# A change to a kernel

A Trainium2 kernel in raw Bass. Each change is traced through the code before it is run; then its result is given, and at the end why.

## The inputs

From the reference program:

~~~python
kernel_name = 'mk_sandwich_d1_jaxref_r8_7fdab2'
_drawn_inputs = setup_inputs
def setup_inputs(seed: int=0):
    np.random.seed(seed)
    _w = jnp.asarray
    def _L0_attn_setup():
        import jax, jax.numpy as jnp
        import numpy as np
        B, T, C, R = (8, 128, 128, 64)
        EPS = 1e-05
        key = jax.random.key(seed)
        ks = jax.random.split(key, 8)
        x = jax.random.normal(ks[0], (B, T, C), dtype=jnp.float32)
        W_attn = jax.random.normal(ks[1], (3 * C, C), dtype=jnp.float32) * 0.02
        W_proj = jax.random.normal(ks[2], (C, C), dtype=jnp.float32) * 0.02
        lora_attn_A = jax.random.normal(ks[3], (C, R), dtype=jnp.float32) * 0.02
        lora_attn_B = jax.random.normal(ks[4], (R, 3 * C), dtype=jnp.float32) * 0.02
        lora_proj_A = jax.random.normal(ks[5], (C, R), dtype=jnp.float32) * 0.02
        lora_proj_B = jax.random.normal(ks[6], (R, C), dtype=jnp.float32) * 0.02
        bn_gamma = jnp.ones((3 * C,), dtype=jnp.float32)
        bn_beta = jnp.zeros((3 * C,), dtype=jnp.float32)
        return {'x': x, 'W_attn': W_attn, 'W_proj': W_proj, 'lora_attn_A': lora_attn_A, 'lora_attn_B': lora_attn_B, 'lora_proj_A': lora_proj_A, 'lora_proj_B': lora_proj_B, 'bn_gamma': bn_gamma, 'bn_beta': bn_beta}
    _L0_attn_in = _L0_attn_setup()
    def _L0_ffn_setup():
        import jax, jax.numpy as jnp
        import numpy as np
        E = 16
        F_C = 2.0
        D = 128
        I = 4 * D
        IS = 2 * D
        B, S = (4, 128)
        key = jax.random.key(seed)
        ks = jax.random.split(key, 8)
        w = 0.02
        return {'hidden_states': jax.random.normal(ks[0], (B, S, D), dtype=jnp.float32), 'gate_w': jax.random.normal(ks[1], (E, D), dtype=jnp.float32) * w, 'Wg': jax.random.normal(ks[2], (E, I, D), dtype=jnp.float32) * w, 'Wu': jax.random.normal(ks[3], (E, I, D), dtype=jnp.float32) * w, 'Wd': jax.random.normal(ks[4], (E, D, I), dtype=jnp.float32) * w, 'Sg': jax.random.normal(ks[5], (IS, D), dtype=jnp.float32) * w, 'Su': jax.random.normal(ks[6], (IS, D), dtype=jnp.float32) * w, 'Sd': jax.random.normal(ks[7], (D, IS), dtype=jnp.float32) * w}
    _L0_ffn_in = _L0_ffn_setup()
    _d = {'L0_attn_x': _L0_attn_in['x'], 'L0_attn_W_attn': _L0_attn_in['W_attn'], 'L0_attn_W_proj': _L0_attn_in['W_proj'], 'L0_attn_lora_attn_A': _L0_attn_in['lora_attn_A'], 'L0_attn_lora_attn_B': _L0_attn_in['lora_attn_B'], 'L0_attn_lora_proj_A': _L0_attn_in['lora_proj_A'], 'L0_attn_lora_proj_B': _L0_attn_in['lora_proj_B'], 'L0_attn_bn_gamma': _L0_attn_in['bn_gamma'], 'L0_attn_bn_beta': _L0_attn_in['bn_beta'], 'L0_ffn_gate_w': _L0_ffn_in['gate_w'], 'L0_ffn_Wg': _L0_ffn_in['Wg'], 'L0_ffn_Wu': _L0_ffn_in['Wu'], 'L0_ffn_Wd': _L0_ffn_in['Wd'], 'L0_ffn_Sg': _L0_ffn_in['Sg'], 'L0_ffn_Su': _L0_ffn_in['Su'], 'L0_ffn_Sd': _L0_ffn_in['Sd']}
    _x0 = _d['L0_attn_x']
    _d['L0_attn_x'] = jax.random.normal(jax.random.fold_in(jax.random.key(seed), 1), (16, 256, 128), dtype=_x0.dtype)
    del _x0
    return _d
def setup_inputs(seed=0):
    import zlib
    import numpy as np
    out = dict(_drawn_inputs(seed))
    spreads = {'L0_attn_bn_gamma': (1.0, 0.2), 'L0_attn_bn_beta': (0.0, 0.1)}
    factors = {}
    for name, (base, spread) in spreads.items():
        noise = np.random.default_rng([zlib.crc32(name.encode()), seed]).standard_normal(out[name].shape)
        drawn = base * np.exp(spread * noise) if base else spread * noise
        out[name] = jnp.asarray(drawn.astype(out[name].dtype))
    for name, factor in factors.items():
        out[name] = (out[name] * factor).astype(out[name].dtype)
    return out
~~~

## The kernel

This version passes the check below. Parts that the changes do not touch are left out, as marked.

~~~python
from contextlib import ExitStack
import concourse.bass as bass
from concourse import mybir
F32 = mybir.dt.float32
BF16 = mybir.dt.bfloat16
F16 = mybir.dt.float16
I32 = mybir.dt.int32
ALU = mybir.AluOpType
ACT = mybir.ActivationFunctionType
AX = mybir.AxisListType.X
P = 128
EPS = 1e-5
MASKED = -1.0e30
ds = bass.ds
def pipeline(eng, body, steps, lo, hi, turn=2):
    for n in range(lo):
        body(n // turn, n % turn)
    with eng.Fori(lo // turn, hi // turn) as h:
        for k in range(turn):
            body(h, k)
    for n in range(hi, steps):
        body(n // turn, n % turn)
def stage(h, k, behind, count, turn=2):
    n = turn * h + k - behind
    if isinstance(n, int) and not 0 <= n < count:
        return None
    return n, h + (k - behind) // turn, (k - behind) % turn
def need(eng, semaphore, value):
    if not isinstance(value, int) or value > 0:
        eng.wait_ge(semaphore, value)
def build(nc, x, low_rank_in, attn_w_in, ffn_w_in, w_experts, out):
    TOK = x.shape[0]
    D = x.shape[1]
    NT = TOK // P
    B = TOK // 256
    R = low_rank_in.shape[0]
    E = w_experts.shape[0]
    CAP = TOK * 2 // E
    NS = CAP // P
    IC = w_experts.shape[2] // (3 * P)
    GU = 2 * IC * P
    SC = (ffn_w_in.shape[1] - E) // (3 * P)
    NG = TOK // 512
    NCH = TOK // P
    ROW = D + E
    DIGITS = 15
    FOUR_BIT = 21
    LEFT = (2 * DIGITS - 2 - FOUR_BIT) // 2 + 1
    UPPER = DIGITS - 8
    SIGNED = 3
    UP64 = 2.0 ** 64
    SCALE = float(D) ** -0.5
    W_UP = 64.0
    XB, OB, AHEAD, LOOKED = 5, 4, 5, 5
    assert D == P and CAP == 512 and E * 8 == P and NCH * E == 512 and NG * 2 == DIGITS + 1
    table = nc.dram_tensor("token_table", [TOK, ROW], F32, kind="Internal").ap()
    SHARES = ((0, 1), (2, 3), (4, 5), (6,), (7,), (8, 9), (10, 11), (12,), (14,), (13, 15))
    LAG = 5
    NPL = len(SHARES)
    planes = [nc.dram_tensor(f"ffn_plane{m}", [TOK, D], F32, kind="Internal").ap() for m in range(NPL)]
    def plane_of(n):
        return [m for m in range(NPL) if n in SHARES[m]][0]
    def opens(n):
        return n == SHARES[plane_of(n)][0]
    def written_before(n):
        share = SHARES[plane_of(n)]
        return share[share.index(n) - 1]
    def closing(m):
        return SHARES[m][-1]
    with ExitStack() as ctx:
        def sb(name, shape, dt=F32):
            return ctx.enter_context(nc.sbuf_tensor(name, shape, dt))
        def sem(name):
            return ctx.enter_context(nc.semaphore(name))
        bank = [ctx.enter_context(nc.psum_tensor(f"bank{i}", [P, 512], F32)) for i in range(8)]
        x_sb = sb("x_sb", [P, NT, D])
        xT = sb("xT", [P, TOK])
        ident = sb("ident", [P, P])
# ... lines 79 to 81 left out
        before = sb("before", [P, P], F16)
# ... lines 83 to 194 left out
        hsum = xn[:, :, :, :].rearrange("p g i d -> p (g i d)")[:, 0:TOK].rearrange("p (t d) -> p t d", d=D)
        arrived = [xT[:, :].rearrange("p (t d) -> p t d", d=D),
                   early[:, :, :].rearrange("p c n -> p (c n)").rearrange("p (t d) -> p t d", d=D)]
# ... lines 198 to 202 left out
        weight = sb("weight", [P, E, NS])
# ... lines 204 to 207 left out
        eo = sb("eo", [P, OB, NS, D])
# ... lines 209 to 278 left out
        plane_loaded = [[sem(f"plane_loaded{i}_{seg}") for seg in range(4)] for i in range(2)]
        plane_added = sem("plane_added")
# ... lines 281 to 298 left out
        kept = sem("kept")
# ... lines 300 to 303 left out
        eo_done = sem("eo_done")
        tail_done = sem("tail_done")
        tail_scaled = sem("tail_scaled")
        eo_scaled = sem("eo_scaled")
        scattered = [sem(f"scattered{i}") for i in range(OB)]
# ... lines 309 to 313 left out
        fin_normed = sem("fin_normed")
        fin_ready_pool = sem("fin_ready_pool")
        fin_ready_dve = sem("fin_ready_dve")
        stored = sem("stored")
        PER_MAX, PER_IDX = 2, 3
        PLACES = 4
        EARLY_ZEROS = 2
        FIRST, PER = 12, 3
        SOFT = ((0, 3 * NT // 4), (3 * NT // 4, NT))
        SOFT_STEP = B + 1
        ON_VECTOR = B - 3
        A_STEPS, A_LO, A_HI = B + 7, 8, B - 2
        def expert(n):
            return n if 0 <= n < E else None
        x_v = x.rearrange("(t q) d -> q t d", q=P)
        out_v = out.rearrange("(t q) d -> q t d", q=P)
        planes_v = [a.rearrange("(q t) d -> q t d", q=P) for a in planes]
        table_v = table.rearrange("(t q) r -> q t r", q=P)
        zeros = hid[:, 0, 0:2, :].rearrange("p c n -> p (c n)")
        TAIL = NPL - 3
        xg_flat = xg[:, :, :, :].rearrange("p k t r -> p (k t r)")
        late_place = [a.rearrange("p (t d) -> p t d", d=D)
                      for a in (w_gu[:, 0, :], w_gu[:, 1, :], xg_flat[:, 0:8 * D], xg_flat[:, 8 * D:16 * D])]
        last_place = hid[:, :, :, :].rearrange("p k c n -> p (k c n)").rearrange("p (t d) -> p t d", d=D)
        LAST = ((0, 4), (4, 12), (12, 20), (20, 28), (28, 32))
        LAST_LOADS = ((0, 4), (4, 12), (12, 20), (20, 32))
        ON_POOL = (0, 2, 3, 6, 7, 10)
        KEPT = 3
# ... lines 342 to 346 left out
        OUT_BANK = (5, 7, 5, 7, 1, 2, 3, 4)
        def quarters_of(step):
            mine = [((step - 3) // 4, (step - 3) % 4)] if 3 <= step < 3 + 4 * KEPT else []
            return mine + ([(KEPT, step - 13)] if step in (13, 14) else [])
        def normed(g, i, width):
            return xn[:, ds(g, 1), i, 0:width].rearrange("p a d -> p (a d)")
        block = ctx.enter_context(nc.Block())
        @block.sync
        def _(sp):
# ... lines 356 to 363 left out
            def zero(m, lo, hi):
                rows = planes[m].rearrange("(q r) d -> q (r d)", q=P).rearrange("q (b n) -> q b n", n=1024)
                sp.dma_start(rows[:, lo:hi, :], zeros.unsqueeze(1).to_broadcast([P, hi - lo, 1024])).then_inc(zeroed, 16)
            sp.wait_ge(zeros_set, 1)
            for m in range(EARLY_ZEROS):
                for b in range(2):
                    zero(m, 2 * b, 2 * b + 2)
            def load_now(n, k):
                need(sp, vals_done, n - 1)
                sp.dma_start(xT_now[:, k, :], xT[:, ds(256 * n, 256)]).then_inc(xT_now_loaded[k], 16)
            def body(h, k):
                if s := stage(h, k, -1, B):
                    load_now(s[0], s[2])
                if s := stage(h, k, 4, B):
                    n, _, kk = s
                    sp.wait_ge(xr_ready, n + 1)
                    sp.dma_start(table_v[:, ds(2 * n, 2), 0:D], xr[:, kk, :, :]).then_inc(xr_stored[kk], 16)
                if s := stage(h, k, 5, B):
                    n, _, kk = s
                    sp.wait_ge(xrT_ready, n + 1)
                    sp.dma_start(xT[:, ds(256 * n, 256)], xrT[:, kk, :]).then_inc(xrT_kept[kk], 16)
# ... lines 385 to 395 left out
                    zero(m, 2 * b, 2 * b + 2)
            def load_plane(m):
                n, k = closing(m), m % 2
                sp.wait_ge(scattered[n % OB], 16 * NS * (n // OB + 1))
                for seg in range(4):
                    t = slice(8 * seg, 8 * seg + 8)
                    if m == TAIL + 1:
                        sp.dma_start(late_place[seg], planes_v[m][:, t, :]).then_inc(late_loaded[seg], 16)
                        continue
                    if m >= 2:
                        sp.wait_ge(plane_added, 4 * (m - 2) + seg + 1)
                    sp.dma_start(arrived[k][:, t, :], planes_v[m][:, t, :]).then_inc(plane_loaded[k][seg], 16)
            for e in range(2, E + 1):
                if e < E:
                    sp.wait_ge(gu_hi_ready, e - 1)
                    sp.wait_ge(gu_lo_ready, e - 1)
                    sp.dma_start(w_gu[:, e % 2, :], w_experts[e, :, 0:GU]).then_inc(gu_loaded[e % 2], 16)
                if e > 2:
                    sp.wait_ge(eo_done, e - 2)
                    sp.dma_start(w_down[:, (e - 1) % 2, :], w_experts[e - 1, :, GU:]).then_inc(down_loaded[(e - 1) % 2], 16)
                for m in range(TAIL + 1):
                    if e == closing(m) + LAG + 2:
                        load_plane(m)
            for m in range(TAIL + 1):
                if closing(m) + LAG + 2 > E:
                    load_plane(m)
            sp.wait_ge(gu_hi_ready, E)
            sp.wait_ge(gu_lo_ready, E)
            sp.wait_ge(xg_turned, E)
            sp.wait_ge(kept, E)
            load_plane(TAIL + 1)
            sp.wait_ge(scattered[(E - 1) % OB], 16 * NS * (E // OB))
            for i, (lo, hi) in enumerate(LAST_LOADS):
                sp.dma_start(last_place[:, lo:hi, :], planes_v[NPL - 1][:, lo:hi, :]).then_inc(sum_loaded[i], 16)
            for g in range(NG):
                on_pool = sum(p < 2 * g + 2 for p in ON_POOL)
                sp.wait_ge(fin_ready_pool, on_pool)
                need(sp, fin_ready_dve, 2 * g + 2 - on_pool)
# ... lines 434 to 436 left out
        def _(pool):
            done = [0]
            def step(ins):
                done[0] += 1
                ins.then_inc(consts_step, 1)
                pool.wait_ge(consts_step, done[0])
            def diagonal(tile, value, base, fill_where=ALU.not_equal):
                return nc.gpsimd.affine_select(out=tile, in_=tile, compare_op=fill_where, fill=value, base=base,
                                               pattern=[[-1, tile.shape[-1]]], channel_multiplier=1)
# ... lines 446 to 455 left out
            def first(h, k):
                if s := stage(h, k, 0, NG):
                    g = s[0]
                    pool.wait_ge(ln1_var, g + 1)
                    need(pool, ln1_done_act, 2 * (g - 1))
                    nc.gpsimd.tensor_tensor(rstd[:, k, :], veps[:, k, :], neg_half[:, 0:4],
                                            ALU.pow).then_inc(ln1_rstd, 1)
# ... lines 463 to 535 left out
            def gather(n):
                k = n % XB
                pool.wait_ge(idx_step, PER_IDX * (n + 1))
                if n >= XB:
                    pool.wait_ge(xg_turned, n - XB + 1)
                    pool.wait_ge(kept, n - XB + 1)
                pool.sem_inc(pool_waited, 1)
                for t in range(NS):
                    nc.gpsimd.indirect_dma_start(
                        out=xg[:, k, t, :], out_offset=None, in_=table[:, :],
                        in_offset=bass.IndirectOffsetOnAxis(ap=idx[:, n, t:t + 1], axis=0)).then_inc(gathered[k], 16)
            def scatter(n):
                k = n % OB
                if n == 0:
                    pool.wait_ge(zeroed, 32 * NPL)
                if n % PLACES == 0:
                    pool.wait_ge(places_ready, n // PLACES + 1)
                if not opens(n):
                    w = written_before(n)
                    pool.wait_ge(scattered[w % OB], 16 * NS * (w // OB + 1))
                if n < E - 1:
                    pool.wait_ge(eo_scaled, n + 1)
                pool.sem_inc(pool_waited, 1)
                for t in range(NS):
                    if n == E - 1:
                        pool.wait_ge(tail_scaled, t + 1)
                    nc.gpsimd.indirect_dma_start(
                        out=planes[plane_of(n)][:, :],
                        out_offset=bass.IndirectOffsetOnAxis(ap=place[:, n, t:t + 1], axis=0),
                        in_=eo[:, k, t, :], in_offset=None,
                        compute_op=ALU.bypass if opens(n) else ALU.add).then_inc(scattered[k], 16)
            for b in range(2):
                pool.wait_ge(xr_stored[b], 16 * (B // 2))
            pool.wait_ge(score_stored, 16)
            for n in range(AHEAD):
                gather(n)
            for n in range(E):
                if n + AHEAD < E:
                    gather(n + AHEAD)
                scatter(n)
            def last_shift(n):
                lo, hi = LAST[n]
                pool.wait_ge(fin_var, n + 1)
                nc.gpsimd.tensor_tensor(fin_rstd[:, lo:hi], fin_veps[:, lo:hi], neg_half[:, 0:hi - lo],
                                        ALU.pow).then_inc(fin_pow, 1)
                nc.gpsimd.tensor_scalar(fin_minus[:, lo:hi], fin_mv[:, lo:hi, 0], -1.0, None, ALU.mult).then_inc(fin_pow, 1)
                pool.wait_ge(fin_pow, 2 * n + 2)
                nc.gpsimd.tensor_tensor(fin_less[:, lo:hi], fin_minus[:, lo:hi], fin_rstd[:, lo:hi],
                                        ALU.mult).then_inc(fin_shift, 1)
            def last_adds(n):
                lo, hi = LAST[n]
                for p in range(lo // 2, hi // 2):
                    if p in ON_POOL:
                        pool.wait_ge(fin_normed, 2 * p + 2)
                        t = slice(2 * p, 2 * p + 2)
                        nc.gpsimd.tensor_tensor(x_sb[:, t, :], x_sb[:, t, :], hsum[:, t, :],
                                                ALU.add).then_inc(fin_ready_pool, 1)
# ... lines 593 to 597 left out
        def _(pe):
            pe.wait_ge(consts_ready, 1)
            def prepare(part):
                if part == 0:
                    pe.wait_ge(attn_loaded, 16 * 2)
                    nc.tensor.matmul(bank[3][:, 0:384], ident[:, :], wa[:, :], start=True, stop=False)
                    nc.tensor.matmul(bank[3][:, 0:384], aat[:, :], ab[:, :], start=False, stop=True).then_inc(prep_pe, 1)
                    nc.tensor.matmul(bank[4][:, 0:D], ident[:, :], wp[:, :], start=True, stop=False)
                    nc.tensor.matmul(bank[4][:, 0:D], pat[:, :], pb[:, :], start=False, stop=True).then_inc(prep_pe, 1)
                elif part == 1:
                    pe.wait_ge(prep_act, 2)
# ... lines 609 to 611 left out
                    last.then_inc(prep_pe, 1)
                    nc.tensor.transpose(bank[6][:, 0:P], wmp[:, :], ident[:, :]).then_inc(prep_pe, 1)
                else:
                    pe.wait_ge(prep_act, 4)
# ... lines 616 to 724 left out
            def turn_queries(n):
                need(pe, z_copied, n)
                need(pe, xrT_ready, n - 6)
                nc.tensor.matmul(bank[0][:, 0:256], mix[:, :], xT[:, ds(256 * n, 256)],
                                 start=True, stop=True).then_inc(z_done, 1)
# ... lines 730 to 744 left out
            def out_quarter(g, j):
                pe.wait_ge(sh_hid, SC * (g + 1))
                if j == 0 and 2 <= g <= KEPT:
                    pe.wait_ge(sh_out_copied, g - 1)
                for c in range(SC):
                    last = nc.tensor.matmul(bank[OUT_BANK[g]][:, j * D:(j + 1) * D],
                                            shid_of[g][:, c, j * P:(j + 1) * P], sd[:, c, :],
                                            start=c == 0, stop=c == SC - 1)
                if j == 3:
                    last.then_inc(sh_out_done, 1)
            def out_quarters(g, lo, hi):
                for j in range(lo, hi):
                    out_quarter(g, j)
            def sum_counts(i):
                pe.wait_ge(counted, i + 1)
                if i >= SIGNED:
                    pe.wait_ge(counted_act, i - SIGNED + 1)
                nc.tensor.matmul(bank[6][:, 0:7], same_expert[:, :], count[:, :],
                                 start=True, stop=True).then_inc(counts_summed, 1)
# ... lines 764 to 803 left out
            def look_up(n):
                pe.wait_ge(started_ready, n + 1)
                if n >= 1:
                    pe.wait_ge(idx_step, PER_IDX * n)
                for t in range(NS):
                    last = nc.tensor.matmul(bank[0][:, t * 33:t * 33 + 33], started[:, n % 2, t * P:(t + 1) * P],
                                            rank_steps[:, n, :], start=True, stop=True)
                last.then_inc(looked_up, 1)
            def turn_tokens(n):
                k = n % XB
                pe.wait_ge(gathered[k], 16 * NS * (n // XB + 1))
                if n >= 1:
                    pe.wait_ge(xgT_lo_ready, n)
                for t in range(NS):
                    last = nc.tensor.transpose(bank[1][:, t * P:(t + 1) * P], xg[:, k, t, 0:D], ident[:, :])
                last.then_inc(xg_turned, 1)
            def product(dst, k, c):
                cols = slice(c * P, (c + 1) * P)
                nc.tensor.matmul(dst, w_gu_hi[:, k, cols], xgT_hi[:, k, :], start=True, stop=False)
                nc.tensor.matmul(dst, w_gu_hi[:, k, cols], xgT_lo[:, k, :], start=False, stop=False)
                return nc.tensor.matmul(dst, w_gu_lo[:, k, cols], xgT_hi[:, k, :], start=False, stop=True)
            def gate_up(n, c):
                if c == 0:
                    pe.wait_ge(gu_lo_ready, n + 1)
                    pe.wait_ge(gu_hi_ready, n + 1)
                    pe.wait_ge(xgT_hi_ready, n + 1)
                    pe.wait_ge(xgT_lo_ready, n + 1)
                need(pe, gelu_done, IC * n + c - 1)
                product(bank[2 + c % 2][:, :], n % 2, c).then_inc(gate_done, 1)
                need(pe, hid_done, IC * n + c - 1)
                product(bank[4 + c % 2][:, :], n % 2, IC + c).then_inc(up_done, 1)
            def down(n):
# ... lines 836 to 840 left out
                for t in range(NS):
# ... lines 842 to 845 left out
                    if tail:
                        last.then_inc(tail_done, 1)
                if not tail:
                    last.then_inc(eo_done, 1)
            look_up(0)
            out_quarters(4, 3, 4)
# ... lines 852 to 866 left out
            for n in range(E + 1):
# ... lines 868 to 877 left out
                if n + LOOKED < E:
                    look_up(n + LOOKED)
                if n < E:
                    gate_up(n, 3)
            pe.wait_ge(eo_scaled, E - 1)
            pe.wait_ge(tail_scaled, NS)
            def sum_tail(b):
                if b % 2 == 0:
                    pe.wait_ge(plane_loaded[TAIL % 2][b // 2], 16 * (TAIL // 2 + 1))
                nc.tensor.matmul(bank[b][:, :], ident[:, :], arrived[TAIL % 2][:, 4 * b:4 * b + 4, :],
                                 start=True, stop=False)
            def sum_running(b):
                if b % 2 == 0:
                    pe.wait_ge(plane_added, 4 * (TAIL - 1) + b // 2 + 1)
                nc.tensor.matmul(bank[b][:, :], ident[:, :], hsum[:, 4 * b:4 * b + 4, :], start=False, stop=False)
            def sum_late(b):
                if b % 2 == 0:
                    pe.wait_ge(late_loaded[b // 2], 16)
                nc.tensor.matmul(bank[b][:, :], ident[:, :], late_place[b // 2][:, b % 2 * 4:b % 2 * 4 + 4, :],
                                 start=False, stop=False)
            def sum_last(b):
                for i, (lo, hi) in enumerate(LAST_LOADS):
                    if lo == 4 * b:
                        pe.wait_ge(sum_loaded[i], 16)
                nc.tensor.matmul(bank[b][:, :], ident[:, :], last_place[:, 4 * b:4 * b + 4, :],
                                 start=False, stop=True).then_inc(summed, 1)
            for b in range(8):
                sum_tail(b)
            for b in range(8):
                sum_running(b)
            for b in range(4):
                sum_late(b)
            sum_last(0)
            for b in range(4, 8):
# ... lines 912 to 916 left out
        def _(act):
# ... lines 918 to 920 left out
            def prepare(part):
                if part == 0:
                    act.wait_ge(prep_pe, 2)
                    nc.scalar.activation(wm_raw[:, :], bank[3][:, 0:384], ACT.Copy).then_inc(prep_act, 1)
                    nc.scalar.activation(wmp[:, :], bank[4][:, 0:D], ACT.Copy).then_inc(prep_act, 1)
                elif part == 1:
                    act.wait_ge(prep_pe, 4)
                    nc.scalar.activation(wmT[:, :].rearrange("p (r k) -> p k r", k=3),
                                         bank[5][:, 0:384].rearrange("p (k r) -> p k r", k=3),
                                         ACT.Copy).then_inc(prep_act, 1)
                    nc.scalar.activation(wmpT[:, :], bank[6][:, 0:P], ACT.Copy).then_inc(prep_act, 1)
                else:
                    act.wait_ge(prep_pe, 6)
                    nc.scalar.activation(wn[:, :, :], bank[3][:, 0:384].rearrange("p (k r) -> p k r", k=3),
                                         ACT.Copy).then_inc(prep_act, 1)
                    nc.scalar.activation(p2T_raw[:, :], bank[4][:, 0:D], ACT.Copy).then_inc(prep_act, 1)
            def first_norm(h, k):
                if s := stage(h, k, 0, NG):
# ... lines 939 to 988 left out
            def soft_exponents(p):
                act.wait_ge(soft_dve[p], 2)
                lo, hi = SOFT[p]
                nc.scalar.activation(logit[:, lo:hi, :], logit[:, lo:hi, :], ACT.Exp).then_inc(soft_exp[p], 1)
            def copy_queries(n, k):
                act.wait_ge(z_done, n + 1)
                need(act, scores_done, n - 1)
                nc.scalar.activation(zT[:, k, :], bank[0][:, 0:256], ACT.Identity,
                                     bias=mix_bias[:, 0:1]).then_inc(z_copied, 1)
# ... lines 998 to 1005 left out
            def count_signs(i):
                k = i % 2
                act.wait_ge(search_step, FIRST + PER * i)
                nc.scalar.activation(below[:, :], cand[:, k, 3:4].bitcast(F32), ACT.Copy, scale=UP64).then_inc(below_ready, 1)
                act.wait_ge(below_ready, i - SIGNED + 1)
                nc.scalar.activation(signs[:, :], by_expert[:, :], ACT.Sign, bias=below[:, 0:1],
                                     scale=UP64 * (1.0 - 2.0 ** -24), accum_out=count[:, 2:3]).then_inc(counted_act, 1)
            def shared(g):
                for c in range(SC):
                    if SIGNED <= SC * g + c < DIGITS:
                        count_signs(SC * g + c)
                    act.wait_ge(sh_gate_done, SC * g + c + 1)
                    need(act, sh_hid, SC * (g - 1) + c + 1)
                    nc.scalar.activation(sgelu[:, c, :], bank[1 + c][:, :], ACT.Gelu).then_inc(sh_gelu, 1)
                    act.wait_ge(sh_up_done, SC * g + c + 1)
                    nc.scalar.activation(sup[:, c, :], bank[3 + c][:, :], ACT.Copy).then_inc(sh_up, 1)
                    for of, j in quarters_of(SC * g + c - 1):
                        if j == 3:
                            keep_out(of)
            def keep_out(g):
                act.wait_ge(sh_out_done, g + 1)
                nc.scalar.activation(hsum[:, 4 * g:4 * g + 4, :],
                                     bank[OUT_BANK[g]][:, :].rearrange("p (j d) -> p j d", d=D),
                                     ACT.Copy).then_inc(sh_out_copied, 1)
            for g in range(NG):
                shared(g)
            keep_out(KEPT)
            def weights_hi(n):
                k = n % 2
                act.wait_ge(gu_loaded[k], 16 * (n // 2 + 1))
                need(act, up_done, IC * (n - 1))
                nc.scalar.activation(w_gu_hi[:, k, :], w_gu[:, k, :], ACT.Copy, scale=W_UP).then_inc(gu_hi_ready, 1)
            def tokens_hi(n):
                act.wait_ge(xg_turned, n + 1)
                need(act, up_done, IC * (n - 1))
                nc.scalar.activation(xgT_hi[:, n % 2, :], bank[1][:, :], ACT.Copy).then_inc(xgT_hi_ready, 1)
            def gelus(n, c):
                act.wait_ge(gate_done, IC * n + c + 1)
                need(act, hid_done, IC * n + c - 1)
                nc.scalar.activation(gelu[:, c % 2, :], bank[2 + c % 2][:, :], ACT.Gelu,
                                     scale=1.0 / W_UP).then_inc(gelu_done, 1)
            weights_hi(0)
            act.wait_ge(consts_ready, 3)
            act.wait_ge(rank_pe, 3)
            nc.scalar.activation(rank_steps[:, :, 0:32], bank[0][:, :].rearrange("p (e j) -> p e j", j=32),
                                 ACT.Copy).then_inc(rank_act, 1)
            for g in range(KEPT + 1, NG):
                keep_out(g)
            tokens_hi(0)
            for n in range(E):
                gelus(n, 0)
                if n + 1 < E:
                    weights_hi(n + 1)
                gelus(n, 1)
                if n + 1 < E:
                    tokens_hi(n + 1)
                gelus(n, 2)
                gelus(n, 3)
            for n, (lo, hi) in enumerate(LAST):
                act.wait_ge(fin_shift, n + 1)
                for i in range(lo, hi):
                    nc.scalar.activation(hsum[:, i, :], bank[i // 4][:, i % 4 * D:i % 4 * D + D], ACT.Identity,
                                         bias=fin_less[:, i:i + 1], scale=fin_rstd[:, i:i + 1]).then_inc(fin_normed, 1)
        @block.vector
        def _(dve):
# ... lines 1071 to 1074 left out
            def stats(h, j, k):
# ... lines 1076 to 1087 left out
                dve.wait_ge(ln1_step, 2 + LN1 * (g + 1))
                nc.vector.tensor_scalar(veps[:, k, :], mv[:, k, :, 1], EPS, None, ALU.add).then_inc(ln1_var, 1)
                if before_this:
                    shift_and_norm(g - 1, 1 - k, 1)
            def shift_and_norm(g, k, i):
                if i == 0:
                    dve.wait_ge(ln1_rstd, g + 1)
                    need(dve, ln1_done_act, 2 * (g - 1))
                    nc.vector.scalar_tensor_tensor(out=shiftm[:, k, :], in0=mv[:, k, :, 0], scalar=-1.0,
                                                   in1=rstd[:, k, :], op0=ALU.mult, op1=ALU.mult).then_inc(ln1_shift, 1)
                nc.vector.tensor_scalar(normed(g, i, D), x_sb[:, ds(4 * g + i, 1), :].rearrange("p a d -> p (a d)"),
                                        mv[:, k, i, 0:1], rstd[:, k, i:i + 1], ALU.subtract,
                                        ALU.mult).then_inc(ln1_done, 1)
# ... lines 1101 to 1204 left out
            def soft_less_max(p):
                lo, hi = SOFT[p]
                dve.wait_ge(logits_done, hi // 2)
                lg = bank[(7, 1)[p]][:, 0:(hi - lo) * E].rearrange("p (t e) -> p t e", e=E)
                nc.vector.tensor_reduce(rmax[:, lo:hi], lg, AX, ALU.max).then_inc(soft_dve[p], 1)
                dve.wait_ge(soft_dve[p], 1)
                nc.vector.tensor_tensor(logit[:, lo:hi, :], lg, rmax[:, lo:hi].unsqueeze(2).to_broadcast([P, hi - lo, E]),
                                        ALU.subtract).then_inc(soft_dve[p], 1)
            def soft_sum(p):
                lo, hi = SOFT[p]
                dve.wait_ge(soft_exp[p], 1)
                nc.vector.tensor_reduce(rsum[:, lo:hi], logit[:, lo:hi, :], AX, ALU.add).then_inc(soft_dve[p], 1)
            def soft_scale(p):
                lo, hi = SOFT[p]
                dve.wait_ge(soft_dve[p], 3)
                nc.vector.reciprocal(rinv[:, lo:hi], rsum[:, lo:hi]).then_inc(soft_dve[p], 1)
                dve.wait_ge(soft_dve[p], 4)
                nc.vector.tensor_tensor(score[:, lo:hi, :], logit[:, lo:hi, :],
                                        rinv[:, lo:hi].unsqueeze(2).to_broadcast([P, hi - lo, E]),
                                        ALU.mult).then_inc(soft_dve[p], 1)
# ... lines 1225 to 1297 left out
                def flat(a):
                    return a[:, :, :].rearrange("p e j -> p (e j)")
# ... lines 1300 to 1320 left out
            def start_slots(n):
                if n >= 2:
                    dve.wait_ge(looked_up, n - 1)
                nc.vector.tensor_scalar(started[:, n % 2, :], slot_row[:, :], first_rank[:, n:n + 1], None,
                                        ALU.is_ge).then_inc(started_ready, 1)
            def index(n):
                dve.wait_ge(looked_up, n + 1)
                lk = bank[0][:, 0:NS * 33].rearrange("p (t j) -> p t j", j=33)
                nc.vector.tensor_tensor(passed[:, :, :], lk[:, :, 0:32], slot_col[:, :, :], ALU.is_le).then_inc(idx_step, 1)
                dve.wait_ge(idx_step, PER_IDX * n + 1)
                nc.vector.tensor_reduce(passed_sum[:, :], passed[:, :, :], AX, ALU.add).then_inc(idx_step, 1)
                dve.wait_ge(idx_step, PER_IDX * n + 2)
                nc.vector.scalar_tensor_tensor(out=idx[:, n, :], in0=lk[:, :, 32], scalar=32.0, in1=passed_sum[:, :],
                                               op0=ALU.mult, op1=ALU.add).then_inc(idx_step, 1)
            def places(b):
                of = slice(PLACES * b, PLACES * (b + 1))
                dve.wait_ge(idx_step, PER_IDX * PLACES * (b + 1))
                nc.vector.tensor_scalar(low_part[:, of, :], idx[:, of, :], P - 1, 5, ALU.bitwise_and,
                                        ALU.logical_shift_left).then_inc(place_step, 1)
                dve.wait_ge(place_step, b + 1)
                nc.vector.scalar_tensor_tensor(out=place[:, of, :], in0=idx[:, of, :], scalar=7, in1=low_part[:, of, :],
                                               op0=ALU.logical_shift_right, op1=ALU.bitwise_or).then_inc(places_ready, 1)
            def add_plane(m, seg):
                dve.wait_ge(plane_loaded[m % 2][seg], 16 * (m // 2 + 1))
                if m >= 1:
                    dve.wait_ge(plane_added, 4 * (m - 1) + seg + 1)
                for t in (slice(8 * seg, 8 * seg + 4), slice(8 * seg + 4, 8 * seg + 8)):
                    last = nc.vector.tensor_tensor(hsum[:, t, :], hsum[:, t, :], arrived[m % 2][:, t, :], ALU.add)
                last.then_inc(plane_added, 1)
            def keep_scores(n):
                dve.wait_ge(gathered[n % XB], 16 * NS * (n // XB + 1))
                nc.vector.tensor_scalar(weight[:, n, :].unsqueeze(2), xg[:, n % XB, :, D + n:D + n + 1], 1.0 / W_UP, None,
                                        ALU.mult).then_inc(kept, 1)
            def weights_lo(n):
                k = n % 2
                dve.wait_ge(gu_hi_ready, n + 1)
                need(dve, up_done, IC * (n - 1))
                for cols in (slice(0, GU // 2), slice(GU // 2, GU)):
                    last = nc.vector.scalar_tensor_tensor(out=w_gu_lo[:, k, cols], in0=w_gu[:, k, cols], scalar=W_UP,
                                                          in1=w_gu_hi[:, k, cols], op0=ALU.mult, op1=ALU.subtract)
                last.then_inc(gu_lo_ready, 1)
            def tokens_lo(n):
                k = n % 2
                dve.wait_ge(xgT_hi_ready, n + 1)
                need(dve, up_done, IC * (n - 1))
                nc.vector.tensor_tensor(xgT_lo[:, k, :], bank[1][:, :], xgT_hi[:, k, :],
                                        ALU.subtract).then_inc(xgT_lo_ready, 1)
            def scale_out(n):
                k = n % OB
                if n >= OB:
                    dve.wait_ge(scattered[k], 16 * NS * (n // OB))
                dve.wait_ge(kept, n + 1)
                if n == E - 1:
                    for t in range(NS):
                        dve.wait_ge(tail_done, t + 1)
                        nc.vector.tensor_scalar(eo[:, k, t, :], bank[2 + t][:, 0:D],
                                                weight[:, n, t:t + 1], None, ALU.mult).then_inc(tail_scaled, 1)
                    return
                dve.wait_ge(eo_done, n + 1)
                nc.vector.tensor_tensor(eo[:, k, :, :], bank[6 + n % 2][:, :].rearrange("p (t d) -> p t d", d=D),
                                        weight[:, n, :].unsqueeze(2).to_broadcast([P, NS, D]),
                                        ALU.mult).then_inc(eo_scaled, 1)
            def hidden(n, c):
                if c == 0:
                    need(dve, eo_done, n - 1)
                dve.wait_ge(gelu_done, IC * n + c + 1)
                dve.wait_ge(up_done, IC * n + c + 1)
                nc.vector.tensor_tensor(hid[:, n % 2, c, :], gelu[:, c % 2, :], bank[4 + c % 2][:, :],
                                        ALU.mult).then_inc(hid_done, 1)
            for n in range(2):
                start_slots(n)
            for n in range(LOOKED):
                index(n)
                if n + 2 < LOOKED:
                    start_slots(n + 2)
            places(0)
            weights_lo(0)
            tokens_lo(0)
            keep_scores(0)
            ADDS = {}
            for m in range(TAIL):
                for seg in range(4):
                    at = E if m == TAIL - 1 else closing(m) + LAG + (seg + 2) // 4
                    ADDS.setdefault(at, []).append((m, seg))
            dve.wait_ge(zeroed, 32 * NPL)
            dve.wait_ge(sh_out_copied, NG)
            for n in range(E + 1):
                later = n + LOOKED
                adds = ADDS.get(n, ())
                if n < E:
                    hidden(n, 0)
                if later < E:
                    start_slots(later)
                if n + 1 < E:
                    weights_lo(n + 1)
                if n >= 1:
                    scale_out(n - 1)
                if n < E:
                    hidden(n, 1)
                if n + 1 < E:
                    tokens_lo(n + 1)
                    keep_scores(n + 1)
                if n < E:
                    hidden(n, 2)
                if n == E - 1:
                    hidden(n, 3)
                for m, seg in adds:
                    if seg >= 2 and n < E:
                        add_plane(m, seg)
                if n < E - 1:
                    hidden(n, 3)
                if later < E:
                    index(later)
                    if later % PLACES == PLACES - 1:
                        places(later // PLACES)
                for m, seg in adds:
                    if seg < 2 or n == E:
                        add_plane(m, seg)
            def last_stats(n):
                lo, hi = LAST[n]
                for i in range(lo, hi):
                    if i % 4 == 0:
                        dve.wait_ge(summed, i // 4 + 1)
                    nc.vector.bn_stats(fin_stat[:, i, :], bank[i // 4][:, i % 4 * D:i % 4 * D + D]).then_inc(fin_step, 1)
            def last_var(n):
                lo, hi = LAST[n]
                dve.wait_ge(fin_step, lo + hi)
                for i in range(lo, hi):
                    nc.vector.bn_aggr(fin_mv[:, i, :], fin_stat[:, i, :]).then_inc(fin_step, 1)
                dve.wait_ge(fin_step, 2 * hi)
                nc.vector.tensor_scalar(fin_veps[:, lo:hi], fin_mv[:, lo:hi, 1], EPS, None, ALU.add).then_inc(fin_var, 1)
            def last_add(n):
                lo, hi = LAST[n]
                for p in range(lo // 2, hi // 2):
                    if p not in ON_POOL:
                        dve.wait_ge(fin_normed, 2 * p + 2)
                        t = slice(2 * p, 2 * p + 2)
                        nc.vector.tensor_tensor(x_sb[:, t, :], x_sb[:, t, :], hsum[:, t, :],
                                                ALU.add).then_inc(fin_ready_dve, 1)
# ... lines 1460 to 1466 left out
def kernel(**inputs):
# ... lines 1468 to 1473 left out
    n_exp, hidden, d = wg.shape
# ... lines 1475 to 1487 left out
    args = {k: nc.dram_tensor(f"in_{k}", v.shape, mybir.dt.from_np(v.dtype), kind="ExternalInput").ap()
            for k, v in arrays.items()}
    out = nc.dram_tensor("out", (x.shape[0] * x.shape[1], d), F32, kind="ExternalOutput").ap()
# ... lines 1491 to 1494 left out
~~~

## The check

Each version is built for the chip and then run in the instruction-level simulator with its race detector on. The run must end, and the outputs must be finite and agree with the reference within bounds. A version can fail by a data race, a semaphore race, a deadlock, NaN or inf, wrong values, a read of memory that it has not written, or a refusal by the build. The simulator fills memory that was never written with NaN and refuses most reads of bytes that still belong to an earlier tile.

## Change 1, to the kernel above

~~~diff
--- before.py
+++ after.py
@@ -51,11 +51,12 @@
     UP64 = 2.0 ** 64
     SCALE = float(D) ** -0.5
     W_UP = 64.0
-    XB, OB, AHEAD, LOOKED = 5, 4, 5, 5
+    XB, OB, AHEAD, LOOKED = 5, 5, 5, 5
     assert D == P and CAP == 512 and E * 8 == P and NCH * E == 512 and NG * 2 == DIGITS + 1
     table = nc.dram_tensor("token_table", [TOK, ROW], F32, kind="Internal").ap()
-    SHARES = ((0, 1), (2, 3), (4, 5), (6,), (7,), (8, 9), (10, 11), (12,), (14,), (13, 15))
-    LAG = 5
+    SHARES = ((0,), (1,), (2,), (3,), (4,), (5, 6), (7, 8), (9,), (10, 12), (11, 13), (14, 15))
+    LOAD_AT = (5, 6, 7, 8, 10, 12, 15, 16)
+    ORDER = tuple(range(13)) + (14, 13, 15)
     NPL = len(SHARES)
     planes = [nc.dram_tensor(f"ffn_plane{m}", [TOK, D], F32, kind="Internal").ap() for m in range(NPL)]
     def plane_of(n):
@@ -317,7 +318,7 @@
         stored = sem("stored")
         PER_MAX, PER_IDX = 2, 3
         PLACES = 4
-        EARLY_ZEROS = 2
+        EARLY_ZEROS = 3
         FIRST, PER = 12, 3
         SOFT = ((0, 3 * NT // 4), (3 * NT // 4, NT))
         SOFT_STEP = B + 1
@@ -330,7 +331,7 @@
         planes_v = [a.rearrange("(q t) d -> q t d", q=P) for a in planes]
         table_v = table.rearrange("(t q) r -> q t r", q=P)
         zeros = hid[:, 0, 0:2, :].rearrange("p c n -> p (c n)")
-        TAIL = NPL - 3
+        LATE = NPL - 2
         xg_flat = xg[:, :, :, :].rearrange("p k t r -> p (k t r)")
         late_place = [a.rearrange("p (t d) -> p t d", d=D)
                       for a in (w_gu[:, 0, :], w_gu[:, 1, :], xg_flat[:, 0:8 * D], xg_flat[:, 8 * D:16 * D])]
@@ -399,7 +400,7 @@
                 sp.wait_ge(scattered[n % OB], 16 * NS * (n // OB + 1))
                 for seg in range(4):
                     t = slice(8 * seg, 8 * seg + 8)
-                    if m == TAIL + 1:
+                    if m == LATE:
                         sp.dma_start(late_place[seg], planes_v[m][:, t, :]).then_inc(late_loaded[seg], 16)
                         continue
                     if m >= 2:
@@ -413,18 +414,16 @@
                 if e > 2:
                     sp.wait_ge(eo_done, e - 2)
                     sp.dma_start(w_down[:, (e - 1) % 2, :], w_experts[e - 1, :, GU:]).then_inc(down_loaded[(e - 1) % 2], 16)
-                for m in range(TAIL + 1):
-                    if e == closing(m) + LAG + 2:
+                for m, at in enumerate(LOAD_AT):
+                    if e == at:
                         load_plane(m)
-            for m in range(TAIL + 1):
-                if closing(m) + LAG + 2 > E:
-                    load_plane(m)
+            load_plane(LATE - 1)
             sp.wait_ge(gu_hi_ready, E)
             sp.wait_ge(gu_lo_ready, E)
             sp.wait_ge(xg_turned, E)
             sp.wait_ge(kept, E)
-            load_plane(TAIL + 1)
-            sp.wait_ge(scattered[(E - 1) % OB], 16 * NS * (E // OB))
+            load_plane(LATE)
+            sp.wait_ge(scattered[(E - 1) % OB], 16 * NS * ((E - 1) // OB + 1))
             for i, (lo, hi) in enumerate(LAST_LOADS):
                 sp.dma_start(last_place[:, lo:hi, :], planes_v[NPL - 1][:, lo:hi, :]).then_inc(sum_loaded[i], 16)
             for g in range(NG):
@@ -572,7 +571,7 @@
             for n in range(E):
                 if n + AHEAD < E:
                     gather(n + AHEAD)
-                scatter(n)
+                scatter(ORDER[n])
             def last_shift(n):
                 lo, hi = LAST[n]
                 pool.wait_ge(fin_var, n + 1)
@@ -881,28 +880,21 @@
                     gate_up(n, 3)
             pe.wait_ge(eo_scaled, E - 1)
             pe.wait_ge(tail_scaled, NS)
-            def sum_tail(b):
-                if b % 2 == 0:
-                    pe.wait_ge(plane_loaded[TAIL % 2][b // 2], 16 * (TAIL // 2 + 1))
-                nc.tensor.matmul(bank[b][:, :], ident[:, :], arrived[TAIL % 2][:, 4 * b:4 * b + 4, :],
-                                 start=True, stop=False)
-            def sum_running(b):
-                if b % 2 == 0:
-                    pe.wait_ge(plane_added, 4 * (TAIL - 1) + b // 2 + 1)
-                nc.tensor.matmul(bank[b][:, :], ident[:, :], hsum[:, 4 * b:4 * b + 4, :], start=False, stop=False)
             def sum_late(b):
                 if b % 2 == 0:
                     pe.wait_ge(late_loaded[b // 2], 16)
                 nc.tensor.matmul(bank[b][:, :], ident[:, :], late_place[b // 2][:, b % 2 * 4:b % 2 * 4 + 4, :],
                                  start=False, stop=False)
+            def sum_running(b):
+                if b % 2 == 0:
+                    pe.wait_ge(plane_added, 4 * (LATE - 1) + b // 2 + 1)
+                nc.tensor.matmul(bank[b][:, :], ident[:, :], hsum[:, 4 * b:4 * b + 4, :], start=True, stop=False)
             def sum_last(b):
                 for i, (lo, hi) in enumerate(LAST_LOADS):
                     if lo == 4 * b:
                         pe.wait_ge(sum_loaded[i], 16)
                 nc.tensor.matmul(bank[b][:, :], ident[:, :], last_place[:, 4 * b:4 * b + 4, :],
                                  start=False, stop=True).then_inc(summed, 1)
-            for b in range(8):
-                sum_tail(b)
             for b in range(8):
                 sum_running(b)
             for b in range(4):
@@ -1044,6 +1036,16 @@
                 need(act, hid_done, IC * n + c - 1)
                 nc.scalar.activation(gelu[:, c % 2, :], bank[2 + c % 2][:, :], ACT.Gelu,
                                      scale=1.0 / W_UP).then_inc(gelu_done, 1)
+            def scale_out(n):
+                k = n % OB
+                if n >= OB:
+                    act.wait_ge(scattered[k], 16 * NS * (n // OB))
+                act.wait_ge(kept, n + 1)
+                act.wait_ge(eo_done, n + 1)
+                for t in range(NS):
+                    last = nc.scalar.activation(eo[:, k, t, :], bank[6 + n % 2][:, t * D:(t + 1) * D], ACT.Copy,
+                                                scale=weight[:, n, t:t + 1])
+                last.then_inc(eo_scaled, 1)
             weights_hi(0)
             act.wait_ge(consts_ready, 3)
             act.wait_ge(rank_pe, 3)
@@ -1056,6 +1058,8 @@
                 gelus(n, 0)
                 if n + 1 < E:
                     weights_hi(n + 1)
+                if n >= 1:
+                    scale_out(n - 1)
                 gelus(n, 1)
                 if n + 1 < E:
                     tokens_hi(n + 1)
@@ -1365,21 +1369,14 @@
                 need(dve, up_done, IC * (n - 1))
                 nc.vector.tensor_tensor(xgT_lo[:, k, :], bank[1][:, :], xgT_hi[:, k, :],
                                         ALU.subtract).then_inc(xgT_lo_ready, 1)
-            def scale_out(n):
+            def scale_tail(n):
                 k = n % OB
-                if n >= OB:
-                    dve.wait_ge(scattered[k], 16 * NS * (n // OB))
+                dve.wait_ge(scattered[k], 16 * NS * (n // OB))
                 dve.wait_ge(kept, n + 1)
-                if n == E - 1:
-                    for t in range(NS):
-                        dve.wait_ge(tail_done, t + 1)
-                        nc.vector.tensor_scalar(eo[:, k, t, :], bank[2 + t][:, 0:D],
-                                                weight[:, n, t:t + 1], None, ALU.mult).then_inc(tail_scaled, 1)
-                    return
-                dve.wait_ge(eo_done, n + 1)
-                nc.vector.tensor_tensor(eo[:, k, :, :], bank[6 + n % 2][:, :].rearrange("p (t d) -> p t d", d=D),
-                                        weight[:, n, :].unsqueeze(2).to_broadcast([P, NS, D]),
-                                        ALU.mult).then_inc(eo_scaled, 1)
+                for t in range(NS):
+                    dve.wait_ge(tail_done, t + 1)
+                    nc.vector.tensor_scalar(eo[:, k, t, :], bank[2 + t][:, 0:D],
+                                            weight[:, n, t:t + 1], None, ALU.mult).then_inc(tail_scaled, 1)
             def hidden(n, c):
                 if c == 0:
                     need(dve, eo_done, n - 1)
@@ -1397,24 +1394,23 @@
             weights_lo(0)
             tokens_lo(0)
             keep_scores(0)
-            ADDS = {}
-            for m in range(TAIL):
-                for seg in range(4):
-                    at = E if m == TAIL - 1 else closing(m) + LAG + (seg + 2) // 4
-                    ADDS.setdefault(at, []).append((m, seg))
+            def adds_of(n):
+                lo = 5 * (n - 4) // 2 + n % 2 if n >= 4 else 0
+                return range(lo, 4 * LATE) if n == E else range(lo, lo + 3 - n % 2) if n >= 4 else range(0)
             dve.wait_ge(zeroed, 32 * NPL)
             dve.wait_ge(sh_out_copied, NG)
             for n in range(E + 1):
                 later = n + LOOKED
-                adds = ADDS.get(n, ())
                 if n < E:
                     hidden(n, 0)
                 if later < E:
                     start_slots(later)
                 if n + 1 < E:
                     weights_lo(n + 1)
-                if n >= 1:
-                    scale_out(n - 1)
+                if n == E:
+                    scale_tail(E - 1)
+                for q in adds_of(n)[0:2]:
+                    add_plane(q // 4, q % 4)
                 if n < E:
                     hidden(n, 1)
                 if n + 1 < E:
@@ -1422,20 +1418,13 @@
                     keep_scores(n + 1)
                 if n < E:
                     hidden(n, 2)
-                if n == E - 1:
-                    hidden(n, 3)
-                for m, seg in adds:
-                    if seg >= 2 and n < E:
-                        add_plane(m, seg)
-                if n < E - 1:
                     hidden(n, 3)
                 if later < E:
                     index(later)
                     if later % PLACES == PLACES - 1:
                         places(later // PLACES)
-                for m, seg in adds:
-                    if seg < 2 or n == E:
-                        add_plane(m, seg)
+                for q in adds_of(n)[2:]:
+                    add_plane(q // 4, q % 4)
             def last_stats(n):
                 lo, hi = LAST[n]
                 for i in range(lo, hi):
~~~

### Trace

**Step 1, hunks in order.**
- `OB` 4→5: `eo` grows by 2048 bytes per partition, plus one more `scattered` semaphore. `SHARES` has 11 planes; `LAG` goes, `LOAD_AT` and `ORDER` appear.
- `EARLY_ZEROS` 2→3. `TAIL` (7) is replaced by `LATE` = 9.
- sync: late plane is m == 9; plane load times come from `LOAD_AT`; the last wait uses `(E - 1) // OB + 1`.
- gpsimd: `scatter(ORDER[n])`, so 14 comes before 13.
- tensor: `sum_tail` goes; `sum_running` opens banks 0 to 7 with `start=True`.
- scalar: new `scale_out`, reading banks 6/7 and `weight`, writing `eo`, incrementing `eo_scaled`.
- vector: only `scale_tail` is left; `adds_of` sets the adds; `hidden(n, 3)` is unconditional.

**Step 2, coverage.** `SHARES` holds 0..15 once each. Closings are 0,1,2,3,4,6,8,9,12,13,15. `ORDER` has 16 entries, each expert once. Each opener precedes its adder: 5/6, 7/8, 10/12, 11/13, 14/15.

**Step 3, zeroing.** Does `zeroed` reach `32 * NPL` = 352? Three planes with two DMAs of 16 give 96. The later zeros sit in left-out lines; the planes left for them are 11−3 = 8, as 10−2 = 8 before. The printed call has the same two-block form, so nothing printed contradicts 352.

**Step 4, `scattered` values.** Slot 0 serves 0,5,10,15; slot 1: 1,6,11; slot 2: 2,7,12; slot 3: 3,8,13; slot 4: 4,9,14.
- `scatter(6)`: scattered[0] ≥ 128, meaning 0 and 5.
- `scatter(12)`: scattered[0] ≥ 192, through 10.
- `scatter(13)`: scattered[1] ≥ 192, through 11.
- `scatter(15)`: scattered[4] ≥ 192, through 14.
- Last load: scattered[0] ≥ 64·4 = 256, through 15.

Can two in-flight scatters share a count? `scatter(n)` follows the scaling of n, which waits for `16 * NS * (n // OB)`, the full count of n−5. For 15, `scale_tail` waits 192. DMA increments come from engines that finish independently, but every wait asks for a full total, and no later batch is in flight before that total is reached. Swapping 14 and 13 uses different slots, and `eo_scaled` ≥ 15 before 14 also covers 13. Closed.

**Step 5, `eo` and banks 6/7.** The scalar engine waits `scattered[k]`, `kept` ≥ n+1 and `eo_done` ≥ n+1, then issues four activations; the last increments. The Trainium skill states that ScalarE's queue is strict FIFO and that engine-attached updates fire on completion, so the last covers the earlier three. `weight[:, n, :]` is written by `keep_scores(n)`, covered by `kept`. Experts 0..14 are scaled at trips 1..15, reaching `eo_scaled` = 15 = E−1. Bank reuse by `down` is partly left out. Even through `hid_done` alone, `hidden(n,3)` needs `gelus(n,3)`, which stands after `scale_out(n-1)` in the scalar queue.

**Step 6, operand legality.** `ACT.Copy` with `scale=weight[:, n, t:t+1]` is fp32 [128,1], input [128,128] in PSUM, output fp32 SBUF. ScalarE may read PSUM, and its scale may be a per-partition pointer. The kernel passes a pointer scale with Identity and an immediate one with Copy; the Trainium skill does not say that Copy refuses a pointer scale. This leaves some doubt over a builder check. The function computes x·weight, as the vector product did.

**Step 7, adds.** `adds_of`: n=4: 0..2; 5: 3,4; 6: 5..7; 7: 8,9; 8: 10..12; 9: 13,14; 10: 15..17; 11: 18,19; 12: 20..22; 13: 23,24; 14: 25..27; 15: 28,29; 16: 30..35. That is 36 segments = planes 0..8, contiguous and once each. `plane_added` for q becomes q+1, matching the wait `4 * (m - 1) + seg + 1`.

**Step 8, can the loads and adds deadlock?**
- Plane 0, load at e=5, needs `eo_done` ≥ 3 and scatter 0; used at n=4. Scatter 0 follows `gather(5)`, whose `index(5)` is at n=0. The weights for expert 5 are issued before the plane, so `weights_lo(5)` at n=4 is served.
- Plane 1, e=6: `eo_done` ≥ 4; first used by q=4 at n=5.
- Plane 2, e=7: `plane_added` 1..4, from n=4,5; used at n=7.
- Plane 3, e=8: added 5..8, from n=5,6; used at the end of n=8.
- Plane 4, e=10: added 9..12, done at n=8; used at n=10.
- Plane 5, e=12: added 13..16, done at n=10; used at n=12.
- Plane 6, e=15: added 17..20, from n=10,11; scatter 8; `gu_lo_ready` ≥ 14 from n=12; `eo_done` ≥ 13. Its q=24 is wanted at n=13 before `hidden(13,1)`. This is the tightest: is `down(12)` reachable then? The old vector `scale_out(12)` waited for the same `eo_done` ≥ 13 at the same place, before `hidden(13,1)`, so the unchanged tensor order supplies it without that instruction. The new scalar wait stands before `gelus(13,1)`; the printed `gate_up(13,3)` is the first product needing that gelu, and it also needed `hidden(13,1)` before. Closed.
- Plane 7, e=16: added 21..24, done at n=13; `eo_done` ≥ 14; used at n=15.
- Plane 8, after the loop: scatter 12 (scattered[2] ≥ 192), added 25..28 from n=13,14; used at n=16.

**Step 9, earlier overwriting of `xT` and `early`.** The load into `xT` moves from e=8 to e=5, into `early` from e=10 to e=6. Each waits for a completed scatter, behind `eo_scaled`, issued on the scalar queue after every `keep_out`. Thus all shared output products are done. Apart from `add_plane`, the printed expert loop reads neither buffer. Other uses of `early` are left out. Reloads wait for the matching segment's `plane_added`.

**Step 10, final sums.** `sum_running` waits `plane_added` ≥ 33..36, the last plane added. `start=True` on each bank begins its one group; late and last follow without it. Tokens 16..31 of `sum_late` lie in left-out lines. Banks are free: 6/7 by `eo_scaled` ≥ 15, 2..5 by `tail_scaled` ≥ 4, which itself follows the last gelu and hidden reads. Bank 1 was read before `xgT_lo_ready`, bank 0 before the index steps. Late places wait for `gu_hi_ready`, `gu_lo_ready`, `xg_turned` and `kept` at E, and for scattered[3] ≥ 192 through 13.

**Step 11, pool order.** `places(3)` appears at vector n=10, and `scatter(12)` waits for it before 14 and 13. Gathers end at `gather(15)` before `scatter(10)`; the swap holds none back.

**Step 12, space.** Growth is 2 KiB per partition and one semaphore; totals cannot be formed from the printed lines.

**Step 13, weighing.** No fault is found. The riskiest new access is the scalar write of `eo` slots and read of banks 6/7, closed by `act.wait_ge(scattered[k], 16 * NS * (n // OB))` and `act.wait_ge(eo_done, n + 1)`. Remaining doubts are the pointer scale on Copy, space, and unseen uses of `early`. The forecast is a pass.

Verdict before the run: it passes the check (chance of passing: 82 in 100).

### Result

The version passed the check. It also gave the right result on a Trainium2 chip.

## Why change 1 passed

A near version failed with a data race:

~~~text
RaceCondition: Single-core race (core 0)
READ(ffn_plane10) without proper synchronization with prior op WRITE(ffn_plane10) that updates scattered0 to 208, but this READ only waited on scattered0 >= 192. Both are SDMA packets (numbered per (queue, engine) ring, over the whole run, in the order their producers registered them): prior is packet #124 on SWDGE queue 0 (qPoolDynamic) engine 0; current is packets on HWDGE queue of SP (qSPDynamicHW) engines 0,1,2,3,4,5,6,7,8,9,10,11,12,13,14,15 (#152 on engine 0): different DMA queues, and nothing but a waited semaphore orders packets across queues. Remedy: wait the earlier DMA's semaphore b [cut]
[cut]
~~~

From that version to this one:

~~~diff
--- before.py
+++ after.py
@@ -424,5 +424,5 @@
             sp.wait_ge(kept, E)
             load_plane(LATE)
-            sp.wait_ge(scattered[(E - 1) % OB], 16 * NS * (E // OB))
+            sp.wait_ge(scattered[(E - 1) % OB], 16 * NS * ((E - 1) // OB + 1))
             for i, (lo, hi) in enumerate(LAST_LOADS):
                 sp.dma_start(last_place[:, lo:hi, :], planes_v[NPL - 1][:, lo:hi, :]).then_inc(sum_loaded[i], 16)
~~~

With `OB` at 5, slot 0 carries experts 0, 5, 10 and 15. Each expert adds 16 · 4 = 64 to `scattered[0]`, so it ends at 256. The last plane is `(14, 15)`, plane 10, and expert 15's scatter adds into it just before sync reads it into `last_place`.

The easiest break is the stale count `16 * NS * (E // OB)`. With `OB` = 4 it gave 256, expert 15's full total in slot 3. With `OB` = 5 it gives only 192, which expert 10 already reached. In the near version sync could therefore read `ffn_plane10` while expert 15's first scatter DMA, the one raising `scattered0` to 208, was unordered with it. That is exactly the message.

This version waits `16 * NS * ((E - 1) // OB + 1)` = 64 · 4 = 256, which needs all four DMAs of expert 15. Expert 14 has landed too, because `scatter(15)` waits for `scattered[4]` at 192 before it adds.

The rule that decides is in the DMA skill page and the message alike: the queues do not order a DMA after an earlier one on a different queue; waiting for the earlier one's completion semaphore at its full count does. Reuse of each slot is safe since the scaling of n waits for the full count of n−5.

The trace in hindsight. The forecast was right. Step 4 decided it: it recounted the slots for `OB` = 5 and found the last wait at 256, through expert 15, which is the value the near version lacked. Steps 7 and 8 also hold: 36 segments, once each, with each plane loaded before its add. The result settles the doubts of step 6 (a pointer scale with `ACT.Copy`), step 12 (space) and step 9 (unseen uses of `early`). Steps 3, 5, 9 and 10 rested partly on left-out lines and said so. Step 13 named the `eo` and bank 6/7 access as riskiest, while the near run failed at the last plane's load.

To carry over. When the number of slots in a semaphore ring changes, recompute every wait from the last user's index, as n // slots + 1. A form such as E // slots is the full count only while the slots divide E.
